# A change to a kernel

A Trainium2 kernel in raw Bass. Each change is traced through the code before it is run; then its result is given, and at the end why.

## The inputs

From the reference program:

~~~python
kernel_name = 'mk_flamingo_gated_d2_seqx_r4_6f9f0f'
~~~

The reference program's inputs, by name, type and shape:

~~~text
x: float32 [32, 256, 256]
ctx_1024: float32 [32, 256, 256]
mask_1x1xSxS2_fk1: float32 [1, 1, 256, 256]
g_xattn: float32 [2]
g_ffn: float32 [2]
L0_xattn_Wq: float32 [256, 256]
L0_xattn_bq: float32 [256]
L0_xattn_Wk: float32 [256, 256]
L0_xattn_bk: float32 [256]
L0_xattn_Wv: float32 [256, 256]
L0_xattn_bv: float32 [256]
L0_xattn_Wo: float32 [256, 256]
L0_xattn_bo: float32 [256]
L0_ffn_gate_w: float32 [64, 256]
L0_ffn_gate_b: float32 [64]
L0_ffn_w1: float32 [64, 176, 256]
L0_ffn_w2: float32 [64, 256, 176]
L0_ffn_w3: float32 [64, 176, 256]
L0_ffn_ws1: float32 [352, 256]
L0_ffn_ws2: float32 [256, 352]
L0_ffn_ws3: float32 [352, 256]
L1_xattn_W_Q: float32 [256, 1024]
L1_xattn_W_K: float32 [256, 1024]
L1_xattn_W_V: float32 [256, 1024]
L1_xattn_W_O: float32 [1024, 256]
L1_ffn_router_w: float32 [8, 256]
L1_ffn_w1: float32 [8, 256, 1024]
L1_ffn_b1: float32 [8, 1024]
L1_ffn_w2: float32 [8, 1024, 256]
L1_ffn_b2: float32 [8, 256]
~~~

## The kernel

This version passes the check below. Parts that the changes do not touch are left out, as marked.

~~~python
from contextlib import ExitStack
import concourse.bass as bass
from concourse import mybir
# ... lines 4 to 9 stand in the diff
P = 128
BATCH, S, D = 32, 256, 256
ST = S // P
DC = D // P
HEADS = 16
DEPTH = D // HEADS
# ... lines 16 to 21 stand in the diff
BIG_SLOT = 1.0e6
E0, TOPK, CAP0, I0 = 64, 6, 128, 176
SI = 2 * I0
SI_CHUNKS = [(0, 128), (128, 128), (256, SI - 256)]
I0_CHUNKS = [(0, 128), (128, I0 - 128)]
DK = 64
HD = HEADS * DK
# ... lines 29 to 34 left out
def after(eng, sem, value, alone=None):
    if isinstance(value, int) and value <= 0:
        return
    eng.wait_ge(sem, value)
    if alone is not None and not isinstance(value, int):
        eng.sem_inc(alone, 1)
class Chain:
    def __init__(self, eng, sem, size, step, alone=None):
        self.eng, self.sem, self.size, self.base, self.count = eng, sem, size, step * size, 0
        self.alone = alone
# ... lines 45 to 47 left out
    def wait(self):
        after(self.eng, self.sem, self.base + self.count, self.alone)
    def end(self):
        assert self.count == self.size, (self.count, self.size)
class Fills:
    def __init__(self, per, present):
        self.per, self.present = per, present
    def upto(self, turn, n, bank=None):
        if not isinstance(turn, int):
            step = self.per if bank is None else self.per // 2
            return turn * step + (self.upto(1, n, bank) - step)
        return sum(self.present(r, m) and (r < turn or m <= n) and bank in (None, m % 2)
                   for r in range(-1, turn + 1) for m in range(self.per))
def tiles(ap):
    return ap.rearrange("(t p) d -> p t d", p=P)
def attention_and_router(nc, sb, psum, sem, io, dram, keep, NB):
    wq, wk, wv, wo = (sb(n, [P, DC, D]) for n in ("wq", "wk", "wv", "wo"))
    gate_w = sb("gate_w", [P, DC, E0])
    ws1, ws3 = sb("ws1", [P, DC, SI]), sb("ws3", [P, DC, SI])
    ws2 = sb("ws2", [P, 3, D])
    bq, bk = sb("bq", [P, DC]), sb("bk", [P, DC])
# ... lines 69 to 79 stand in the diff
    expert_base = sb("expert_base", [P, E0])
    x_in = sb("x_in", [P, ST, D])
    stats = sb("stats", [P, ST, 6])
    mv = sb("mv", [P, ST, 2])
    var_eps = sb("var_eps", [P, ST])
    rstd = sb("rstd", [P, ST])
    xln = sb("xln", [P, ST, D])
# ... lines 87 to 95 stand in the diff
    probsT = sb("probsT", [P, 2 * PACK, ST, S])
    oT = sb("oT", [P, 2, S])
    inv_sum = sb("inv_sum", [P, 2, ST, PACK])
    attn = sb("attn", [P, ST, D])
    attnT = sb("attnT", [P, DC, S])
    xr = sb("xr", [P, ST, D])
    stats2 = sb("stats2", [P, ST, 6])
    mv2 = sb("mv2", [P, ST, 2])
    var_eps2 = sb("var_eps2", [P, ST])
    rstd2 = sb("rstd2", [P, ST])
    xf = sb("xf", [P, ST, D])
# ... lines 107 to 131 left out
    ps_s = [psum(f"ps_s{i}") for i in range(2)]
    ps_t = [psum(f"ps_t{i}") for i in range(2)]
    ps_o = [psum(f"ps_o{i}") for i in range(2)]
    ps_m = [psum(f"ps_m{i}") for i in range(2)]
    s_const = sem("a_const_loaded")
    s_zero = sem("a_zeros_stored")
    s_x = sem("a_x_loaded")
    s_ctx = sem("a_ctx_loaded")
# ... lines 140 to 142 left out
    s_pc = sem("a_pool_consts")
    s_setup = sem("a_vector_setup")
    s_tanh = sem("a_tanh_ready")
    s_zset = sem("a_zero_rows_ready")
    v_waits, p_waits = sem("a_vector_waits"), sem("a_pool_waits")
    v_ln = sem("a_ln1_chain")
    p_rs1 = sem("a_rstd1_ready")
    p_rs1c = sem("a_rstd1_chain")
    v_xln = sem("a_xln_ready")
# ... lines 152 to 158 stand in the diff
    v_m = sem("a_scores_masked")
    a_e = sem("a_probs_ready")
    t_t = sem("a_probsT_in_psum")
    te = [sem("a_probsT_even_ready"), sem("a_probsT_odd_ready")]
    t_pv = sem("a_pv_done")
    a_o, t_o = sem("a_oT_ready"), sem("a_o_in_psum")
    v_inv = sem("a_inv_sum")
    v_on = sem("a_attn_ready")
# ... lines 167 to 170 left out
    v_st = sem("a_ln2_chain")
    p_rs2 = sem("a_rstd2_ready")
    p_rs2c = sem("a_rstd2_chain")
# ... lines 174 to 192 left out
    GROUPS = HEADS // PACK
    N_CONST = 16
    with nc.Block() as block:
        @block.sync
        def _(sp):
            for dst, src in ((wq, io["wq"]), (wk, io["wk"]), (wv, io["wv"]), (wo, io["wo"]),
                             (gate_w, io["gate_w"]), (ws1, io["ws1"]), (ws3, io["ws3"])):
                sp.dma_start(dst[:], src.rearrange("(c p) n -> p c n", p=P)).then_inc(s_const, 16)
            sp.dma_start(ws2[:, 0:2, :], io["ws2"][0:256].rearrange("(c p) n -> p c n", p=P)).then_inc(s_const, 16)
            sp.dma_start(ws2[0:SI - 256, 2, :], io["ws2"][256:SI]).then_inc(s_const, 16)
            sp.dma_start(bq[:], io["bq"].rearrange("(c p) -> p c", p=P), allow_slow_non_contiguous=True).then_inc(s_const, 16)
            sp.dma_start(bk[:], io["bk"].rearrange("(c p) -> p c", p=P), allow_slow_non_contiguous=True).then_inc(s_const, 16)
            sp.dma_start(bv[:], io["bv"].rearrange("(a n) -> a n", a=1).broadcast_to([P, D])).then_inc(s_const, 16)
            sp.dma_start(bo[:], io["bo"].rearrange("(a n) -> a n", a=1).broadcast_to([P, D])).then_inc(s_const, 16)
            sp.dma_start(gate_b[:], io["gate_b"].rearrange("(a n) -> a n", a=1).broadcast_to([P, E0])).then_inc(s_const, 16)
            sp.dma_start(mask[:], tiles(io["mask"])).then_inc(s_const, 16)
            sp.dma_start(keep["gates"][:], io["gates"].rearrange("(a n) -> a n", a=1).broadcast_to([P, 4])).then_inc(s_const, 16)
            sp.dma_start(x_in[:], tiles(io["x"][0])).then_inc(s_x, 16)
            sp.dma_start(ctxT[:], tiles(io["ctxT"][0])).then_inc(s_ctx, 16)
            sp.dma_start(xr[:], tiles(io["x"][0])).then_inc(s_xr, 16)
            sp.wait_ge(s_zset, 1)
# ... lines 214 to 240 stand in the diff
        def _(pool):
            pool.memset(zero_rows[:], 0.0).then_inc(s_zset, 1)
            pool.memset(ident[:], 0.0).then_inc(s_pc, 1)
            pool.memset(upper[:], 1.0).then_inc(s_pc, 1)
# ... lines 245 to 256 stand in the diff
                               pattern=[[1, P]], channel_multiplier=-1).then_inc(s_pc, 1)
            def rsqrt(b, mv_, var_eps_, rstd_, chain, stats_done, stats_size, ready):
                after(pool, stats_done, (b + 1) * stats_size, alone=p_waits)
                pool.tensor_scalar(var_eps_[:], mv_[:, :, 1], EPS, None, ALU.add).then_inc(chain, 1)
                pool.wait_ge(chain, b + 1)
                pool.tensor_tensor(rstd_[:], var_eps_[:], minus_half[:], ALU.pow).then_inc(ready, 1)
            def bias_residual(p):
                pool.wait_ge(s_xr, (p + 1) * 16)
                if isinstance(p, int) and p == 0:
                    pool.wait_ge(s_setup, 3)
                for t in range(ST):
                    ins = pool.tensor_tensor(xr[:, t, :], xr[:, t, :], bo[:], ALU.add)
                ins.then_inc(p_xr, 1)
            def scatter(p):
                for t in range(ST):
                    pool.wait_ge(t_pos, p + 1)
                    if t:
                        pool.wait_ge(p_seen, ST * p + t)
                    pool.tensor_tensor(seen[:], seen[:], chosen[:, t, :], ALU.add).then_inc(p_seen, 1)
                after(pool, v_slot, p + 1, alone=p_waits)
                if isinstance(p, int) and p == 0:
                    pool.wait_ge(s_zero, 16 * 8)
                for t in range(ST):
                    for k in range(TOPK):
                        pool.indirect_dma_start(
# ... lines 282 to 317 stand in the diff
                for t in range(ST):
                    c.done(dve.bn_stats(stats[:, t, :], x_in[:, t, :]))
                c.wait()
                for t in range(ST):
                    c.done(dve.bn_aggr(mv[:, t, :], stats[:, t, :]))
                c.wait()
                c.end()
            def layernorm1_apply(b):
                dve.wait_ge(p_rs1, b + 1)
                after(dve, t_xln, b)
                for t in range(ST):
# ... lines 329 to 345 stand in the diff
            def mask_and_max(b, i):
                after(dve, t_s, HEADS * b + i + 1, alone=v_waits)
                after(dve, a_e, HEADS * b + i - 3, alone=v_waits)
                for t in range(ST):
                    ins = dve.tensor_tensor_reduce(
                        out=neg_s[:, i % 4, t, :], in0=ps_s[i % 2][:, t * S:(t + 1) * S], in1=mask[:, t, :],
                        scale=-1.0, scalar=HUGE, op0=ALU.add, op1=ALU.min, accum_out=neg_max[:, i % 4, t:t + 1])
                ins.then_inc(v_m, 1)
            def probsT_evac(b, i):
                dve.wait_ge(t_t, HEADS * b + i + 1)
                after(dve, t_pv, GROUPS * b + i // PACK - 1)
                dve.tensor_copy(probsT[:, i % (2 * PACK), :, :], ps_t[1][:, :]).then_inc(te[1], 1)
            def normalise(b, g):
                dve.wait_ge(t_o, GROUPS * b + g + 1)
# ... lines 360 to 362 left out
                dve.reciprocal(inv_sum[:, g % 2, :, :], o[:, :, :, DEPTH]).then_inc(v_inv, 1)
                dve.wait_ge(v_inv, GROUPS * b + g + 1)
                dve.tensor_tensor(attn[:, :, g * PACK * DEPTH:(g + 1) * PACK * DEPTH].rearrange("p t (h e) -> p t h e", e=DEPTH),
                                  o[:, :, :, 0:DEPTH],
                                  inv_sum[:, g % 2, :, :].unsqueeze(3).broadcast_to([P, ST, PACK, DEPTH]),
                                  ALU.mult).then_inc(v_on, 1)
            def add_attention(p):
                dve.wait_ge(t_wo, p + 1)
                dve.wait_ge(p_xr, p + 1)
                dve.scalar_tensor_tensor(out=xr[:], in0=ps_m[1][:, :], scalar=tanh_g[:, 0:1], in1=xr[:],
                                         op0=ALU.mult, op1=ALU.add).then_inc(v_x1, 1)
                c = Chain(dve, v_st, 4, p, alone=v_waits)
# ... lines 375 to 382 left out
            def layernorm2(p):
                dve.wait_ge(p_rs2, p + 1)
# ... lines 385 to 461 left out
            def ffn_at(p, i):
# ... lines 463 to 478 left out
                    add_shared(p)
                if i == 12:
                    number_slots(p)
                    pick_weights(0)
# ... lines 483 to 494 stand in the diff
                        probsT_evac(b, i - 2)
                    if i >= 7 and i % PACK == 3:
                        normalise(b, (i - 7) // PACK)
# ... lines 498 to 523 stand in the diff
                    act.activation(xlnT[:], ps_m[0][:, :], ACT.Copy).then_inc(a_xln, 1)
# ... lines 525 to 537 stand in the diff
                after(act, t_t, HEADS * b + i - 3)
                for t in range(ST):
                    ins = act.activation(probs[:, i % 4, t, :], neg_s[:, i % 4, t, :], ACT.Exp,
                                         bias=neg_max[:, i % 4, t:t + 1], scale=-1.0)
                ins.then_inc(a_e, 1)
            def probsT_evac(b, i):
                act.wait_ge(t_t, HEADS * b + i + 1)
                after(act, t_pv, GROUPS * b + i // PACK - 1)
                act.activation(probsT[:, i % (2 * PACK), :, :], ps_t[0][:, :], ACT.Copy).then_inc(te[0], 1)
            def oT_evac(b, g):
                act.wait_ge(t_pv, GROUPS * b + g + 1)
                after(act, t_o, GROUPS * b + g - 1)
                act.activation(oT[:, g % 2, :], ps_o[g % 2][:, 0:S], ACT.Copy).then_inc(a_o, 1)
            def ffn_at(p, i):
                if p is None:
                    return
                if i == 0:
                    act.wait_ge(t_ot, p + 1)
                    act.activation(attnT[:], ps_m[0][:, :], ACT.Copy).then_inc(a_ot, 1)
                if i == 5:
                    act.wait_ge(t_xf, p + 1)
                    act.activation(xfT[:], ps_m[0][:, :], ACT.Copy).then_inc(a_xf, 1)
                if i == 6:
                    act.wait_ge(v_rm, p + 1)
                    for t in range(ST):
                        ins = act.activation(r_exp[:, t, :], ps_m[1][:, t * E0:(t + 1) * E0], ACT.Exp,
                                             bias=r_negmax[:, t:t + 1], accum_out=r_sum[:, t:t + 1])
                    ins.then_inc(a_r, 1)
                if i in (7, 8, 9):
# ... lines 567 to 569 left out
                    act.activation(th[0:n, ic % 2, :], ps_m[ic % 2][0:n, 0:S], ACT.Tanh, scale=0.5).then_inc(a_th, 1)
            def batch(b, p, last):
                for i in range(STEPS):
                    if 1 <= i < HEADS + 1:
                        exponentials(b, i - 1)
                    if 2 <= i < HEADS + 2 and i % 2 == 0:
                        probsT_evac(b, i - 2)
                    if i >= 6 and i % PACK == 2:
# ... lines 578 to 597 stand in the diff
                        ins = pe.transpose(dst[:, c * S + t * P:c * S + (t + 1) * P], src[:, t, c * P:(c + 1) * P], ident[:])
                return ins
            def project(b, part):
                if part == 0:
                    pe.wait_ge(v_xln, b + 1)
                    transposed(ps_m[0], xln).then_inc(t_xln, 1)
                if part == 1:
                    pe.wait_ge(a_xln, b + 1)
                    for c in range(DC):
                        for k in range(DC):
                            ins = pe.matmul(ps_m[1][:, c * S:(c + 1) * S], wq[:, k, c * P:(c + 1) * P], xlnT[:, k, :],
                                            start=(k == 0), stop=(k == DC - 1))
                    ins.then_inc(t_q, 1)
                if part == 2:
                    pe.wait_ge(s_ctx, (b + 1) * 16)
                    for c in range(DC):
                        for k in range(DC):
                            ins = pe.matmul(ps_m[0][:, c * S:(c + 1) * S], wk[:, k, c * P:(c + 1) * P], ctxT[:, k, :],
                                            start=(k == 0), stop=(k == DC - 1))
                    ins.then_inc(t_k, 1)
                if part == 3:
                    pe.wait_ge(a_q, b + 1)
                    for t in range(ST):
                        for k in range(DC):
# ... lines 622 to 633 stand in the diff
                after(pe, te[i % 2], HEADS // 2 * b + i // 2)
                for k in range(ST):
                    for t in range(ST):
# ... lines 637 to 643 stand in the diff
                    pe.wait_ge(v_v, b + 1)
                after(pe, v_on, GROUPS * b + g - 1)
# ... lines 646 to 652 stand in the diff
                pe.wait_ge(a_o, GROUPS * b + g + 1)
                for t in range(ST):
                    ins = pe.transpose(ps_o[g % 2][:, S + t * P:S + (t + 1) * P], oT[:, g % 2, t * P:(t + 1) * P], ident[:])
                ins.then_inc(t_o, 1)
            def ffn_at(p, i):
                if p is None:
                    return
                if i == 0:
                    pe.wait_ge(v_on, GROUPS * (p + 1))
                    transposed(ps_m[0], attn).then_inc(t_ot, 1)
                if i == 1:
                    pe.wait_ge(a_ot, p + 1)
                    for t in range(ST):
                        for k in range(DC):
                            ins = pe.matmul(ps_m[1][:, t * D:(t + 1) * D], attnT[:, k, t * P:(t + 1) * P], wo[:, k, :],
                                            start=(k == 0), stop=(k == DC - 1))
                    ins.then_inc(t_wo, 1)
                if i == 5:
                    pe.wait_ge(v_xf, p + 1)
                    transposed(ps_m[0], xf).then_inc(t_xf, 1)
# ... lines 673 to 691 left out
                if i == 11:
                    pe.wait_ge(v_h, 3 * p + 3)
                    for t in range(ST):
                        for ic, (o, n) in enumerate(SI_CHUNKS):
                            ins = pe.matmul(ps_m[1][:, t * D:(t + 1) * D], hidden[0:n, ic, t * P:(t + 1) * P],
                                            ws2[0:n, ic, :], start=(ic == 0), stop=(ic == 2))
                    ins.then_inc(t_z, 1)
                if i == 12:
                    pe.wait_ge(v_ch, p + 1)
                    after(pe, p_seen, ST * p)
                    for t in range(ST):
                        o = ps_m[0][:, t * E0:(t + 1) * E0]
                        pe.matmul(o, ones[:], seen[:], start=True, stop=False)
                        if t:
# ... lines 706 to 735 stand in the diff
    RING = 4
    w1, w3 = sb("w1", [P, RING, DC, I0]), sb("w3", [P, RING, DC, I0])
    w2 = sb("w2", [P, RING, 2, D])
    rows = sb("rows", [P, RING, D])
    rowsT = sb("rowsT", [P, 2, DC, P])
# ... lines 741 to 743 left out
    y = sb("y", [P, 2, D])
# ... lines 745 to 763 left out
    with nc.Block() as block:
        @block.sync
        def _(sp):
            def load(e, r):
                if not (isinstance(e, int) and e < RING):
                    sp.wait_ge(t_y, e - (RING - 1))
                for dst, src in ((w1[:, r], io["w1"][e]), (w3[:, r], io["w3"][e])):
                    sp.dma_start(dst, src.rearrange("(c p) n -> p c n", p=P)).then_inc(s_w[r], 16)
                sp.dma_start(w2[:, r, 0, :], io["w2"][e, 0:P]).then_inc(s_w[r], 16)
                sp.dma_start(w2[0:I0 - P, r, 1, :], io["w2"][e, P:I0]).then_inc(s_w[r], 16)
                sp.dma_start(rows[:, r, :], dram["rows"][bass.ds(e * CAP0, CAP0), :] if not isinstance(e, int)
                             else dram["rows"][e * CAP0:(e + 1) * CAP0, :]).then_inc(s_w[r], 16)
# ... lines 776 to 858 left out
        def _(pool):
            def store(e, r):
                pool.wait_ge(a_y, e + 1)
                dst = dram["y"][e * CAP0:(e + 1) * CAP0, :] if isinstance(e, int) else dram["y"][bass.ds(e * CAP0, CAP0), :]
                pool.dma_start(dst, y[:, r % 2, :]).then_inc(s_y[r % 2], 16)
# ... lines 864 to 868 left out
def attention_and_top(nc, sb, psum, sem, io, dram, keep, NB):
# ... lines 870 to 877 left out
    stats, mv = sb("stats", [P, ST, 6]), sb("mv", [P, ST, 2])
    var_eps, rstd = sb("var_eps", [P, ST]), sb("rstd", [P, ST])
    xln, xlnT = sb("xln", [P, ST, D]), sb("xlnT", [P, DC, S])
    ctxT = sb("ctxT", [P, DC, S])
    qT, kT = sb("qT", [P, HD // P, S]), sb("kT", [P, HD // P, S])
    v = sb("v", [P, ST, HD])
    RING = 8
# ... lines 885 to 890 left out
    stats2, mv2 = sb("stats2", [P, ST, 6]), sb("mv2", [P, ST, 2])
    var_eps2, rstd2 = sb("var_eps2", [P, ST]), sb("rstd2", [P, ST])
# ... lines 893 to 897 left out
    ps_s = [psum(f"ps_c_s{i}") for i in range(4)]
    ps_o = [psum(f"ps_c_o{i}") for i in range(2)]
    ps_m = [psum(f"ps_c_m{i}") for i in range(2)]
    s_x, s_ctx = sem("c_x1_loaded"), sem("c_ctx_loaded")
# ... lines 902 to 904 left out
    v_waits, p_waits = sem("c_vector_waits"), sem("c_pool_waits")
    v_sl, v_add, v_comb = sem("c_slots_copied"), sem("c_rows_chain"), sem("c_x2_ready")
    v_ln, p_rs, p_rsc, v_xln = sem("c_ln_chain"), sem("c_rstd"), sem("c_rstd_chain"), sem("c_xln_ready")
    t_fill = sem("c_fill_in_psum")
    ev = [sem("c_even_fill_ready"), sem("c_odd_fill_ready")]
    t_s, v_m, a_e = sem("c_scores_in_psum"), sem("c_max_ready"), sem("c_probs_ready")
    v_inv, v_vs = sem("c_inv_sums"), sem("c_v_scaled")
    t_pv = sem("c_pv_done")
    ot = [sem("c_attnT_even_ready"), sem("c_attnT_odd_ready")]
    p_x2 = sem("c_x2_kept")
    v_st, p_rs2, p_rs2c, v_xn = sem("c_ln2_chain"), sem("c_rstd2"), sem("c_rstd2_chain"), sem("c_xn_ready")
# ... lines 916 to 920 left out
    F_K, F_V = 2, 6
    F_XLNT, F_WO, F_Q = 10, 11, 12
# ... lines 923 to 927 left out
    def empty(n, copy):
        bank = ps_m[n % 2]
        src = bank[:, :].rearrange("p (c s) -> p c s", c=2)
# ... lines 931 to 935 left out
    with nc.Block() as block:
        @block.sync
        def _(sp):
            sp.dma_start(ctxT[:], tiles(io["ctxT"][0])).then_inc(s_ctx, 16)
# ... lines 940 to 942 left out
            def loads(b):
                sp.wait_ge(v_comb, b + 1)
                sp.dma_start(x1[:], tiles(dram["x1"][b + 1])).then_inc(s_x, 16)
                sp.wait_ge(t_fill, upto(b - 1, F_V + 3))
                sp.dma_start(ctxT[:], tiles(io["ctxT"][b + 1])).then_inc(s_ctx, 16)
# ... lines 948 to 964 left out
        def _(pool):
# ... lines 966 to 968 left out
            def rsqrt(b, mv_, var_eps_, rstd_, chain, stats_done, ready):
                after(pool, stats_done, (b + 1) * 4, alone=p_waits)
                pool.tensor_scalar(var_eps_[:], mv_[:, :, 1], EPS, None, ALU.add).then_inc(chain, 1)
                pool.wait_ge(chain, b + 1)
                pool.tensor_tensor(rstd_[:], var_eps_[:], minus_half[:], ALU.pow).then_inc(ready, 1)
# ... lines 974 to 987 left out
            def batch(b, p, last):
                keep_x2(b)
                if p is not None:
                    rsqrt(p, mv2, var_eps2, rstd2, p_rs2c, v_st, p_rs2)
                if not last:
                    gather(b + 1)
                    rsqrt(b + 1, mv, var_eps, rstd, p_rsc, v_ln, p_rs)
# ... lines 995 to 1003 left out
        def _(dve):
# ... lines 1005 to 1036 left out
            def layernorm1(b):
                dve.wait_ge(p_rs, b + 1)
                after(dve, t_fill, upto(b - 2, F_XLNT) if not (isinstance(b, int) and b == 0) else 0)
                for t in range(ST):
                    ins = dve.tensor_scalar(xln[:, t, :], x2[:, t, :], mv[:, t, 0:1], rstd[:, t:t + 1],
                                            ALU.subtract, ALU.mult)
                ins.then_inc(v_xln, 1)
# ... lines 1044 to 1075 left out
            def tail_at(p, i):
# ... lines 1077 to 1084 left out
                if i == 8:
# ... lines 1086 to 1088 left out
                    for t in range(ST):
                        dst = gate_all[:, t, p * E1:(p + 1) * E1] if isinstance(p, int) else gate_all[:, t, bass.ds(p * E1, E1)]
                        ins = dve.tensor_scalar(dst, r_exp[:, t, :], r_inv[:, t:t + 1], None, ALU.mult)
                    ins.then_inc(v_gate, 1)
            def batch(b, p, last):
# ... lines 1094 to 1167 left out
            def batch(b, p, last):
                for i in range(STEPS):
                    if i < HEADS:
                        exponentials(b, i)
                    if i >= 5 and i % 4 == 1:
                        c = (i - 5) // 2
                        act.wait_ge(t_pv, PAIRS * b + c + 1)
                        act.activation(attnT[:, c, :], ps_o[0][:, 0:S], ACT.Copy).then_inc(ot[0], 1)
                    tail_at(p, i)
                    if not last and i >= HEADS:
                        fill_evac(b, F_K + 2 * (i - HEADS))
                if not last:
                    for n in (F_V + 2, F_XLNT, F_Q, F_Q + 2):
                        fill_evac(b, n)
# ... lines 1182 to 1191 left out
        def _(pe):
# ... lines 1193 to 1198 left out
            def fill(b, n):
# ... lines 1200 to 1225 left out
                else:
                    w, x, first = (wq, xlnT, F_Q) if n >= F_Q else (wk, ctxT, F_K)
# ... lines 1228 to 1237 left out
            def head_scores(b, i):
                c, r = i // 2, DK * (i % 2)
                if i % 4 == 0:
                    n = i // 4
                    for first in (F_K, F_Q):
                        pe.wait_ge(ev[n % 2], upto(b - 1, first + n, n % 2))
                after(pe, a_e, HEADS * b + i - 3)
                for k in range(ST):
                    ins = pe.matmul(ps_s[i % 4][:, k * S:(k + 1) * S], kT[r:r + DK, c, k * P:(k + 1) * P],
                                    qT[r:r + DK, c, :], start=True, stop=True)
                ins.then_inc(t_s, 1)
# ... lines 1249 to 1257 left out
            def batch(b, p, last):
                for i in range(STEPS):
                    if i < HEADS:
                        head_scores(b, i)
                    if p is not None and i == 4:
                        fill(b, F_XNT)
                    if p is not None and i == 6:
                        fill(b, F_ROUTER)
                    if not last and i >= HEADS:
                        fill(b, F_K + 2 * (i - HEADS))
                        fill(b, F_K + 2 * (i - HEADS) + 1)
                    if i >= 4 and i % 2 == 0:
                        pair_values(b, (i - 4) // 2)
                if not last:
                    for n in (F_V + 2, F_V + 3, F_XLNT):
                        fill(b, n)
                fill(b, F_WO)
                if not last:
                    for n in range(F_Q, F_Q + 4):
                        fill(b, n)
# ... lines 1278 to 1344 left out
def expert_choice(nc, sb, psum, sem, io, out, dram, keep, NB):
# ... lines 1346 to 1360 left out
    ps_m = [psum(f"ps_d_m{i}") for i in range(2)]
# ... lines 1362 to 1364 left out
    p_waits = sem("d_pool_waits")
# ... lines 1366 to 1375 left out
    TOKENS = {1: (1, 0, 0), 2: (1, 0, 1), 4: (1, 1, 0), 6: (1, 1, 1),
# ... lines 1377 to 1389 left out
    def part(buf, g, u):
# ... lines 1391 to 1398 left out
    def empty(n, copy):
        bank = ps_m[n % 2]
        if n in TOKENS:
            half, u, c = TOKENS[n]
            return copy(tokT[:, c, u, half * HALF:(half + 1) * HALF], bank[:, 0:HALF])
        g, u = GATES[n] if n in GATES else RESULTS[n]
        return copy(part(gatedT if n in GATES else y, g, u), bank[0:GS, :].rearrange("p (c s) -> p c s", c=2))
    with nc.Block() as block:
        @block.sync
        def _(sp):
# ... lines 1409 to 1419 left out
            def store(p):
                sp.wait_ge(ev[1], upto(p + 1, 5, 1))
                sp.dma_start(pair_of(out, p), x3[:]).then_inc(s_out, 16)
                sp.wait_ge(s_out, 16 * (p + 1))
# ... lines 1424 to 1434 left out
        def _(pool):
            pool.iota(slot_id[:], [[1, CAP1]], base=1, channel_multiplier=0,
                      allow_small_or_imprecise_dtypes=True).then_inc(p_const, 1)
# ... lines 1438 to 1530 left out
        def _(pe):
            def fill(q, n):
                after(pe, ev[n % 2], upto(q, n, n % 2) - 1)
                bank = ps_m[n % 2]
                if n in TOKENS:
                    half, u, c = TOKENS[n]
# ... lines 1537 to 1606 left out
def build(nc, io, out, NB=BATCH, NE=E0, debug=None):
    with ExitStack() as whole:
        stage_name = ["all"]
        def tensor(stack):
            return lambda name, shape, dt=F32: stack.enter_context(nc.sbuf_tensor(f"{stage_name[0]}_{name}", shape, dt))
        def bank(stack):
            return lambda name: stack.enter_context(nc.psum_tensor(name, [P, 512], F32))
        def sem(name):
            return whole.enter_context(nc.semaphore(name))
        dram = debug or {}
        for name, shape in (("x1", (BATCH, S, D)), ("rows", (E0 * CAP0, D)), ("y", (E0 * CAP0, D)),
# ... lines 1618 to 1623 stand in the diff
            "slots_all": sb("slots_all", [P, BATCH * ST, 8], U32), "w_all": sb("w_all", [P, BATCH * ST, 8]),
        }
        with ExitStack() as stage:
            stage_name[0] = "a"
            attention_and_router(nc, tensor(stage), bank(stage), sem, io, dram, keep, NB)
# ... lines 1629 to 1632 left out
        with ExitStack() as layer1_attention:
# ... lines 1634 to 1637 left out
            keep["c_wo"] = c_sb("c_wo", [P, HD // P, D])
            keep["router_w"] = c_sb("router_w", [P, DC, E1])
            with ExitStack() as stage:
                stage_name[0] = "b"
                experts(nc, tensor(stage), bank(stage), sem, io, dram, keep, NE)
            with ExitStack() as stage:
                stage_name[0] = "c"
                attention_and_top(nc, tensor(stage), bank(stage), sem, io, dram, keep, NB)
        keep["pos_all"] = sb("pos_all", [P, ST, BATCH * E1])
        with ExitStack() as stage:
            stage_name[0] = "e"
            choose_tokens(nc, tensor(stage), bank(stage), sem, io, dram, keep, NB)
        with ExitStack() as stage:
            stage_name[0] = "d"
            expert_choice(nc, tensor(stage), bank(stage), sem, io, out, dram, keep, NB)
# ... lines 1653 to 1673 left out
    arrays, io = {}, {}
# ... lines 1675 to 1677 left out
        io[name] = nc.dram_tensor(f"{name}_in", a.shape, _mybir.dt.from_np(a.dtype), kind="ExternalInput").ap()
# ... lines 1679 to 1682 left out
~~~

## The check

Each version is built for the chip and then run in the instruction-level simulator with its race detector on. The run must end, and the outputs must be finite and agree with the reference within bounds. A version can fail by a data race, a semaphore race, a deadlock, NaN or inf, wrong values, a read of memory that it has not written, or a refusal by the build. The simulator fills memory that was never written with NaN and refuses most reads of bytes that still belong to an earlier tile.

## Change 1, to the kernel above

~~~diff
--- before.py
+++ after.py
@@ -4,6 +4,7 @@
 F32 = mybir.dt.float32
 U32 = mybir.dt.uint32
 I32 = mybir.dt.int32
+BF16 = mybir.dt.bfloat16
 ALU = mybir.AluOpType
 ACT = mybir.ActivationFunctionType
 AX = mybir.AxisListType.X
@@ -16,6 +17,9 @@
 HPC = P // DEPTH
 PACK = 4
 PAD = P // PACK
+PARTS = 3
+PRODUCTS = [(0, 0), (0, 1), (1, 0), (1, 1), (0, 2), (2, 0)]
+STACK = len(PRODUCTS) * DEPTH
 NEG = -1.0e9
 EPS = 1e-5
 HUGE = 3.0e38
@@ -69,11 +73,6 @@
     bv, bo = sb("bv", [P, D]), sb("bo", [P, D])
     gate_b = sb("gate_b", [P, E0])
     mask = sb("mask", [P, ST, S])
-    row_id = sb("row_id", [P, 1], I32)
-    head_row_i = sb("head_row_i", [P, 1], I32)
-    head_row = sb("head_row", [P, 1])
-    head_id = sb("head_id", [P, HPC])
-    head_scale = sb("head_scale", [P, HPC])
     upper = sb("upper", [P, P])
     ones = sb("ones", [P, P])
     minus_half = sb("minus_half", [P, 2])
@@ -87,9 +86,11 @@
     xlnT = sb("xlnT", [P, DC, S])
     ctxT = sb("ctxT", [P, DC, S])
     q = sb("q", [P, DC, S])
-    qm = sb("qm", [P, 4, S])
     kT = sb("kT", [P, DC, S])
-    vx = sb("vx", [P, ST, HEADS * PAD])
+    rest = sb("rest", [P, DC, S])
+    parts = {"q": sb("q_parts", [P, PARTS, DC, S], BF16), "k": sb("k_parts", [P, PARTS, DC, S], BF16)}
+    stack = {"q": sb("q_stack", [P, 2, HEADS, S], BF16), "k": sb("k_stack", [P, 2, HEADS, S], BF16)}
+    vx = sb("vx", [P, 2, ST, HEADS * PAD])
     neg_s = sb("neg_s", [P, 4, ST, S])
     neg_max = sb("neg_max", [P, 4, ST])
     probs = sb("probs", [P, 4, ST, S])
@@ -152,7 +153,9 @@
     t_xln = sem("a_xlnT_in_psum")
     a_xln = sem("a_xlnT_ready")
     t_q = sem("a_q_in_psum")
-    a_q, v_q = sem("a_q_ready"), sem("a_head_q_ready")
+    a_q = sem("a_q_ready")
+    p_rest, p_mid, p_parts = sem("a_rest_ready"), sem("a_middle_ready"), sem("a_parts_ready")
+    s_parts, s_stack = sem("a_parts_stored"), sem("a_stack_loaded")
     t_k, a_k = sem("a_k_in_psum"), sem("a_k_ready")
     t_v, v_v = sem("a_v_in_psum"), sem("a_v_ready")
     t_s = sem("a_scores_in_psum")
@@ -214,27 +217,50 @@
             for i in range(8):
                 sp.dma_start(dram["rows"][i * 1024:(i + 1) * 1024].rearrange("(p r) d -> p r d", p=P),
                              zero_rows[:]).then_inc(s_zero, 16)
-            def loads(b):
-                sp.wait_ge(v_xln, b + 1)
-                sp.dma_start(x_in[:], tiles(io["x"][b + 1])).then_inc(s_x, 16)
-                sp.wait_ge(t_v, b + 1)
-                sp.dma_start(ctxT[:], tiles(io["ctxT"][b + 1])).then_inc(s_ctx, 16)
+            def load(b):
+                sp.wait_ge(v_xln, b)
+                sp.dma_start(x_in[:], tiles(io["x"][b])).then_inc(s_x, 16)
+                sp.wait_ge(t_v, b)
+                sp.dma_start(ctxT[:], tiles(io["ctxT"][b])).then_inc(s_ctx, 16)
+            def restack(b, u):
+                for i, name in enumerate(("q", "k")):
+                    sp.wait_ge(p_parts, 2 * b + i + 1)
+                    if not (isinstance(b, int) and b == 0):
+                        sp.wait_ge(s_stack, 16 * 2 * len(PRODUCTS) * b)
+                    sp.dma_start(dram["parts"][i].rearrange("a (c p) s -> p a c s", p=P), parts[name][:]).then_inc(s_parts, 16)
+                sp.wait_ge(s_parts, 32 * (b + 1))
+                if not (isinstance(b, int) and b < 2):
+                    sp.wait_ge(t_s, HEADS * (b - 1))
+                for i, name in enumerate(("q", "k")):
+                    for g, product in enumerate(PRODUCTS):
+                        sp.dma_start(stack[name][g * DEPTH:(g + 1) * DEPTH, u, :, :],
+                                     dram["parts"][i, product[i]].rearrange("(h d) s -> d h s", d=DEPTH)).then_inc(s_stack, 16)
             def store(p):
                 sp.wait_ge(v_z, p + 1)
                 sp.dma_start(tiles(dram["x1"][p]), xr[:]).then_inc(s_store, 16)
                 sp.wait_ge(s_store, (p + 1) * 16)
             def residual(b):
                 sp.dma_start(xr[:], tiles(io["x"][b])).then_inc(s_xr, 16)
-            loads(0)
-            loads(1)
-            store(0)
-            residual(1)
-            with sp.Fori(2, NB - 1) as b:
-                loads(b)
-                store(b - 1)
-                residual(b)
-            store(NB - 2)
-            residual(NB - 1)
+            def batch(b, u, last):
+                if last > 0:
+                    restack(b + 1, 1 - u)
+                if not (isinstance(b, int) and b == 0):
+                    store(b - 1)
+                    residual(b)
+                if last > 2:
+                    load(b + 3)
+            load(1)
+            restack(0, 0)
+            load(2)
+            batch(0, 0, 3)
+            batch(1, 1, 3)
+            with sp.Fori(1, NB // 2 - 2) as half:
+                batch(half * 2, 0, 3)
+                batch(half * 2 + 1, 1, 3)
+            batch(NB - 4, 0, 3)
+            batch(NB - 3, 1, 2)
+            batch(NB - 2, 0, 1)
+            batch(NB - 1, 1, 0)
             store(NB - 1)
             sp.wait_ge(s_zero, 16 * 8)
         @block.gpsimd
@@ -245,12 +271,9 @@
             pool.memset(ones[:], 1.0).then_inc(s_pc, 1)
             pool.memset(seen[:], 0.0).then_inc(s_pc, 1)
             pool.memset(minus_half[:], -0.5).then_inc(s_pc, 1)
-            pool.iota(row_id[:], [[0, 1]], base=0, channel_multiplier=1).then_inc(s_pc, 1)
             pool.iota(expert_base[:], [[CAP0, E0]], base=0, channel_multiplier=0,
                       allow_small_or_imprecise_dtypes=True).then_inc(s_pc, 1)
-            pool.iota(head_id[:], [[1, HPC]], base=0, channel_multiplier=0,
-                      allow_small_or_imprecise_dtypes=True).then_inc(s_pc, 1)
-            pool.wait_ge(s_pc, 8)
+            pool.wait_ge(s_pc, 6)
             pool.affine_select(out=ident[:], in_=ident[:], compare_op=ALU.not_equal, fill=1.0, base=0,
                                pattern=[[-1, P]], channel_multiplier=1).then_inc(s_pc, 1)
             pool.affine_select(out=upper[:], in_=upper[:], compare_op=ALU.is_ge, fill=0.0, base=0,
@@ -282,36 +305,57 @@
                             out=dram["rows"], out_offset=bass.IndirectOffsetOnAxis(ap=slots[:, t, k:k + 1], axis=0),
                             in_=xf[:, t, :], in_offset=None,
                             bounds_check=E0 * CAP0 - 1, oob_is_err=False).then_inc(s_scat, 16)
-            def ffn(p, last=False):
-                bias_residual(p)
-                rsqrt(p, mv2, var_eps2, rstd2, p_rs2c, v_st, 4, p_rs2)
-                if not last:
-                    rsqrt(p + 2, mv, var_eps, rstd, p_rs1c, v_ln, 4, p_rs1)
-                scatter(p)
-            rsqrt(0, mv, var_eps, rstd, p_rs1c, v_ln, 4, p_rs1)
-            rsqrt(1, mv, var_eps, rstd, p_rs1c, v_ln, 4, p_rs1)
-            ffn(0)
-            with pool.Fori(2, NB - 1) as b:
-                ffn(b - 1)
-            ffn(NB - 2, last=True)
-            ffn(NB - 1, last=True)
+            def split(b):
+                for i, (name, src, ready) in enumerate((("q", q, a_q), ("k", kT, a_k))):
+                    n, part = 2 * b + i, parts[name]
+                    after(pool, ready, b + 1, alone=p_waits)
+                    if not (isinstance(b, int) and b == 0 and i == 0):
+                        after(pool, p_parts, n, alone=p_waits)
+                    pool.tensor_tensor(rest[:], src[:], part[:, 0], ALU.subtract).then_inc(p_rest, 1)
+                    after(pool, p_rest, n + 1, alone=p_waits)
+                    pool.tensor_copy(part[:, 1], rest[:]).then_inc(p_mid, 1)
+                    after(pool, p_mid, n + 1, alone=p_waits)
+                    pool.tensor_tensor(part[:, 2], rest[:], part[:, 1], ALU.subtract).then_inc(p_parts, 1)
+            def ln1(b):
+                rsqrt(b, mv, var_eps, rstd, p_rs1c, v_ln, 4, p_rs1)
+            def batch(b, last):
+                first = isinstance(b, int) and b == 0
+                if not first:
+                    bias_residual(b - 1)
+                    rsqrt(b - 1, mv2, var_eps2, rstd2, p_rs2c, v_st, 4, p_rs2)
+                if last > 0:
+                    split(b + 1)
+                if last > 1:
+                    ln1(b + 2)
+                if not first:
+                    scatter(b - 1)
+            ln1(0)
+            split(0)
+            ln1(1)
+            batch(0, 2)
+            batch(1, 2)
+            with pool.Fori(2, NB - 2) as b:
+                batch(b, 2)
+            batch(NB - 2, 1)
+            batch(NB - 1, 0)
+            bias_residual(NB - 1)
+            rsqrt(NB - 1, mv2, var_eps2, rstd2, p_rs2c, v_st, 4, p_rs2)
+            scatter(NB - 1)
             pool.wait_ge(s_scat, 16 * ST * TOPK * NB)
         @block.vector
         def _(dve):
             dve.wait_ge(s_const, 16 * N_CONST)
-            dve.wait_ge(s_pc, 10)
+            dve.wait_ge(s_pc, 8)
             dve.memset(vx[:], 0.0).then_inc(s_setup, 1)
             dve.memset(biased[:], -HUGE).then_inc(s_setup, 1)
             dve.wait_ge(s_tanh, 1)
             dve.tensor_scalar(bo[:], bo[:], tanh_g[:, 0:1], None, ALU.mult).then_inc(s_setup, 1)
             dve.tensor_scalar(mask[:], mask[:], NEG, None, ALU.mult).then_inc(s_setup, 1)
-            dve.tensor_scalar(head_row_i[:], row_id[:], DEPTH.bit_length() - 1, None, ALU.logical_shift_right).then_inc(s_setup, 1)
+            dve.tensor_scalar(bq[:], bq[:], DEPTH ** -0.5, None, ALU.mult).then_inc(s_setup, 1)
             dve.wait_ge(s_setup, 5)
-            dve.memset(vx[:, :, :].rearrange("p t (h e) -> p (t h) e", e=PAD)[:, :, DEPTH], 1.0).then_inc(s_setup, 1)
-            dve.tensor_copy(head_row[:], head_row_i[:]).then_inc(s_setup, 1)
+            for u in range(2):
+                dve.memset(vx[:, u].rearrange("p t (h e) -> p (t h) e", e=PAD)[:, :, DEPTH], 1.0).then_inc(s_setup, 1)
             dve.wait_ge(s_setup, 7)
-            dve.tensor_scalar(head_scale[:], head_id[:], head_row[:, 0:1], DEPTH ** -0.5, ALU.is_equal, ALU.mult).then_inc(s_setup, 1)
-            dve.wait_ge(s_setup, 8)
             def layernorm1(b):
                 c = Chain(dve, v_ln, 4, b, alone=v_waits)
                 dve.wait_ge(s_x, (b + 1) * 16)
@@ -329,17 +373,13 @@
                     ins = dve.tensor_scalar(xln[:, t, :], x_in[:, t, :], mv[:, t, 0:1], rstd[:, t:t + 1],
                                             ALU.subtract, ALU.mult)
                 ins.then_inc(v_xln, 1)
-            def head_q(b, i):
-                if i == 0:
-                    dve.wait_ge(a_q, b + 1)
-                after(dve, t_s, HEADS * b + i - 3)
-                dve.tensor_scalar(qm[:, i % 4, :], q[:, i // HPC, :], head_scale[:, i % HPC:i % HPC + 1], None,
-                                  ALU.mult).then_inc(v_q, 1)
-            def v_evac(b):
+            def v_evac(b, u):
                 dve.wait_ge(t_v, b + 1)
+                if not (isinstance(b, int) and b < 2):
+                    after(dve, t_pv, GROUPS * (b - 1))
                 for t in range(ST):
                     ins = dve.tensor_tensor(
-                        vx[:, t, :].rearrange("p (h e) -> p h e", e=PAD)[:, :, 0:DEPTH],
+                        vx[:, u, t, :].rearrange("p (h e) -> p h e", e=PAD)[:, :, 0:DEPTH],
                         ps_m[1][:, t * D:(t + 1) * D].rearrange("p (h e) -> p h e", e=DEPTH),
                         bv[:].rearrange("p (h e) -> p h e", e=DEPTH), ALU.add)
                 ins.then_inc(v_v, 1)
@@ -483,12 +523,8 @@
                 if i == 13:
                     pick_weights(1)
                     finish_slots(p)
-            def batch(b, p, last):
-                head_q(b, 0)
-                head_q(b, 1)
+            def batch(b, u, p, last):
                 for i in range(STEPS):
-                    if i + 2 < HEADS:
-                        head_q(b, i + 2)
                     if i < HEADS:
                         mask_and_max(b, i)
                     if 2 <= i < HEADS + 2 and i % 2 == 1:
@@ -498,26 +534,29 @@
                     ffn_at(p, i)
                     if not last:
                         if i == 9:
-                            layernorm1(b + 1)
-                        if i == 13:
-                            layernorm1_apply(b + 1)
+                            layernorm1(b + 2)
+                        if i == 15:
+                            layernorm1_apply(b + 2)
                         if i == STEPS - 1:
-                            v_evac(b + 1)
-            layernorm1(0)
-            layernorm1_apply(0)
-            v_evac(0)
-            batch(0, None, False)
-            batch(1, 0, False)
-            with dve.Fori(2, NB - 1) as b:
-                batch(b, b - 1, False)
-            batch(NB - 1, NB - 2, True)
+                            v_evac(b + 2, u)
+            for b in range(2):
+                layernorm1(b)
+                layernorm1_apply(b)
+                v_evac(b, b)
+            batch(0, 0, None, False)
+            batch(1, 1, 0, False)
+            with dve.Fori(1, NB // 2 - 1) as half:
+                batch(half * 2, 0, half * 2 - 1, False)
+                batch(half * 2 + 1, 1, half * 2, False)
+            batch(NB - 2, 0, NB - 3, True)
+            batch(NB - 1, 1, NB - 2, True)
             for i in range(HEADS):
                 ffn_at(NB - 1, i)
         @block.scalar
         def _(act):
             act.wait_ge(s_const, 16 * N_CONST)
             act.activation(tanh_g[:], keep["gates"][:], ACT.Tanh).then_inc(s_tanh, 1)
-            act.wait_ge(s_setup, 8)
+            act.wait_ge(s_setup, 7)
             def project_evac(b, part):
                 if part == 0:
                     act.wait_ge(t_xln, b + 1)
@@ -525,13 +564,16 @@
                     return
                 if part == 1:
                     act.wait_ge(t_q, b + 1)
-                    after(act, v_q, HEADS * b)
-                dst, bank, bias, ready = (q, ps_m[1], bq, a_q) if part == 1 else (kT, ps_m[0], bk, a_k)
-                if part == 2:
+                    after(act, p_parts, 2 * b)
+                    after(act, s_parts, 32 * b)
+                    dst, bank, bias, scale, ready, high = q, ps_m[1], bq, DEPTH ** -0.5, a_q, parts["q"]
+                else:
                     act.wait_ge(t_k, b + 1)
+                    dst, bank, bias, scale, ready, high = kT, ps_m[0], bk, 1.0, a_k, parts["k"]
                 for c in range(DC):
-                    ins = act.activation(dst[:, c, :], bank[:, c * S:(c + 1) * S], ACT.Identity,
-                                         bias=bias[:, c:c + 1], scale=1.0)
+                    act.activation(dst[:, c, :], bank[:, c * S:(c + 1) * S], ACT.Identity, bias=bias[:, c:c + 1], scale=scale)
+                    ins = act.activation(high[:, 0, c, :], bank[:, c * S:(c + 1) * S], ACT.Identity,
+                                         bias=bias[:, c:c + 1], scale=scale)
                 ins.then_inc(ready, 1)
             def exponentials(b, i):
                 act.wait_ge(v_m, HEADS * b + i + 1)
@@ -578,20 +620,22 @@
                         oT_evac(b, (i - 6) // PACK)
                     ffn_at(p, i)
                     if not last and 0 <= i - HEADS < 3:
-                        project_evac(b + 1, i - HEADS)
-            for part in range(3):
-                project_evac(0, part)
+                        project_evac(b + 2, i - HEADS)
+            for b in range(2):
+                for part in range(3):
+                    project_evac(b, part)
             batch(0, None, False)
             batch(1, 0, False)
-            with act.Fori(2, NB - 1) as b:
+            with act.Fori(2, NB - 2) as b:
                 batch(b, b - 1, False)
+            batch(NB - 2, NB - 3, True)
             batch(NB - 1, NB - 2, True)
             for i in range(HEADS):
                 ffn_at(NB - 1, i)
         @block.tensor
         def _(pe):
             pe.wait_ge(s_const, 16 * N_CONST)
-            pe.wait_ge(s_pc, 10)
+            pe.wait_ge(s_pc, 8)
             def transposed(dst, src):
                 for c in range(DC):
                     for t in range(ST):
@@ -622,12 +666,11 @@
                             ins = pe.matmul(ps_m[1][:, t * D:(t + 1) * D], ctxT[:, k, t * P:(t + 1) * P], wv[:, k, :],
                                             start=(k == 0), stop=(k == DC - 1))
                     ins.then_inc(t_v, 1)
-            def head_scores(b, i):
-                pe.wait_ge(v_q, HEADS * b + i + 1)
+            def head_scores(b, u, i):
                 after(pe, v_m, HEADS * b + i - 1)
                 for t in range(ST):
-                    ins = pe.matmul(ps_s[i % 2][:, t * S:(t + 1) * S], qm[:, i % 4, t * P:(t + 1) * P],
-                                    kT[:, i // HPC, :], start=True, stop=True)
+                    ins = pe.matmul(ps_s[i % 2][:, t * S:(t + 1) * S], stack["q"][0:STACK, u, i, t * P:(t + 1) * P],
+                                    stack["k"][0:STACK, u, i, :], start=True, stop=True)
                 ins.then_inc(t_s, 1)
             def head_transpose(b, i):
                 pe.wait_ge(a_e, HEADS * b + i + 1)
@@ -637,7 +680,7 @@
                         ins = pe.transpose(ps_t[i % 2][:, k * S + t * P:k * S + (t + 1) * P],
                                            probs[:, i % 4, t, k * P:(k + 1) * P], ident[:])
                 ins.then_inc(t_t, 1)
-            def group_values(b, g):
+            def group_values(b, u, g):
                 for parity in range(2):
                     pe.wait_ge(te[parity], HEADS // 2 * b + PACK // 2 * (g + 1))
                 if g == 0:
@@ -646,7 +689,7 @@
                 for k in range(ST):
                     for j in range(PACK):
                         h = g * PACK + j
-                        ins = pe.matmul(ps_o[g % 2][j * PAD:(j + 1) * PAD, 0:S], vx[:, k, h * PAD:(h + 1) * PAD],
+                        ins = pe.matmul(ps_o[g % 2][j * PAD:(j + 1) * PAD, 0:S], vx[:, u, k, h * PAD:(h + 1) * PAD],
                                         probsT[:, h % (2 * PACK), k, :], start=(k == 0), stop=(k == ST - 1))
                 ins.then_inc(t_pv, 1)
             def group_turn(b, g):
@@ -706,30 +749,37 @@
                             pe.matmul(o, ones[:], chosen[:, 0, :], start=False, stop=False)
                         ins = pe.matmul(o, upper[:], chosen[:, t, :], start=False, stop=True)
                     ins.then_inc(t_pos, 1)
-            def batch(b, p, last):
-                pe.wait_ge(a_k, b + 1)
-                pe.wait_ge(v_v, b + 1)
+            def batch(b, u, p, last):
+                pe.wait_ge(s_stack, 16 * 2 * len(PRODUCTS) * (b + 1))
                 for i in range(STEPS):
                     if i < HEADS:
-                        head_scores(b, i)
+                        head_scores(b, u, i)
                     if 2 <= i < HEADS + 2:
                         head_transpose(b, i - 2)
                     if i >= 6 and i % PACK == 2:
-                        group_values(b, (i - 6) // PACK)
+                        group_values(b, u, (i - 6) // PACK)
                     if i >= 7 and i % PACK == 3:
                         group_turn(b, (i - 7) // PACK)
                     ffn_at(p, i)
                     if not last and i >= HEADS:
                         if i == HEADS and p is not None:
                             pe.wait_ge(v_slot, p + 1)
-                        project(b + 1, i - HEADS)
+                        project(b + 2, i - HEADS)
             for part in range(4):
                 project(0, part)
-            batch(0, None, False)
-            batch(1, 0, False)
-            with pe.Fori(2, NB - 1) as b:
-                batch(b, b - 1, False)
-            batch(NB - 1, NB - 2, True)
+            pe.wait_ge(v_v, 1)
+            pe.wait_ge(a_k, 1)
+            for part in range(4):
+                project(1, part)
+            pe.wait_ge(v_v, 2)
+            pe.wait_ge(a_k, 2)
+            batch(0, 0, None, False)
+            batch(1, 1, 0, False)
+            with pe.Fori(1, NB // 2 - 1) as half:
+                batch(half * 2, 0, half * 2 - 1, False)
+                batch(half * 2 + 1, 1, half * 2, False)
+            batch(NB - 2, 0, NB - 3, True)
+            batch(NB - 1, 1, NB - 2, True)
             for i in range(HEADS):
                 ffn_at(NB - 1, i)
 def experts(nc, sb, psum, sem, io, dram, keep, NE):
@@ -1618,6 +1668,7 @@
                             ("x3", (BATCH, S, D)), ("x3n", (BATCH, S, D))):
             if name not in dram:
                 dram[name] = nc.dram_tensor(f"{name}_scratch", shape, F32).ap()
+        dram["parts"] = nc.dram_tensor("parts_scratch", (2, PARTS, D, S), BF16).ap()
         sb = tensor(whole)
         keep = {
             "ident": sb("ident", [P, P]), "gates": sb("gates", [P, 4]), "tanh_g": sb("tanh_g", [P, 4]),
~~~

### Trace

1. Hunks in order.
- Constants: BF16, PARTS=3, six PRODUCTS, STACK=96.
- Buffers: the row_id/head_* tiles and `qm` go. `rest`, `q_parts`/`k_parts`, `q_stack`/`k_stack` (two slots u) come, and `vx` gets two slots.
- Semaphores: `v_q` goes; `p_rest`, `p_mid`, `p_parts`, `s_parts`, `s_stack` come.
- SP: `load`, `restack`, and `batch` over pairs.
- Pool: six constants, `split`, and `ln1` two batches ahead.
- DVE: setup counts to 7, `head_q` goes, `v_evac(b, u)`, projection work for b+2.
- ACT: q and k are each written in fp32 and as a bf16 high part, for b+2.
- PE: scores read `stack`; the waits at batch start change; `project(b + 2, ...)`.
- DRAM: `parts` scratch.

2. Constant counts. Pool increments `s_pc` for ident, upper, ones, seen, minus_half, expert_base: 6, matching `wait_ge(s_pc, 6)`. Two affine_selects make 8, and DVE and PE wait 8. DVE `s_setup`: vx, biased, bo, mask, bq make 5, two ones-memsets make 7, and ACT waits 7. These agree.

3. Do the operands fit? `stack[name][g*16:(g+1)*16, u, :, :]` is [16,16,256]; the source `"(h d) s -> d h s"` with d=16 is the same shape. The matmul reads partitions 0:96 of both operands, all 96 written by g=0..5 before `s_stack` reaches 192(b+1). The parts store is [128,3,2,256] on both sides; on the DRAM side a (stride 65536) and c (stride 32768, count 2) merge. Both operands are bf16 in SBUF and the output is fp32 in one half of a bank. GpSimd touches only SBUF here. Legal by the rules known.

4. Is the arithmetic right? rest = q - high, middle = bf16(rest), low = bf16(rest - middle). The six products omit only terms of about 2^-24 and smaller. `bq` is scaled by DEPTH**-0.5 and so is the PSUM value, so q is scaled once. Values hold.

5. Reuse of q and the parts. ACT at part 1 of batch b waits `p_parts` 2b and `s_parts` 32b. For b=1 that is 2 and 32: split(0) has finished and both stores have landed. Pool's writes of middle and low follow `a_q`/`a_k`, which lie behind those waits. DRAM parts are overwritten only after `s_stack` 192b. The stack slot for b is rewritten after `t_s` 16(b-1), the last scores of b-2. `vx` slot u waits `t_pv` 4(b-1), which covers b-2. These orders hold.

6. Does a cycle of waits exist? Prologue: PE project(0), ACT evac, Pool ln1(0), split(0), ln1(1). SP's load(1) needs v_xln 1 and t_v 1, then restack(0) needs p_parts 2. PE project(1) needs v_xln 2, from ln1(1). ACT's evac of q for 1 needs s_parts 32, from restack(0). Middle batch b: PE needs s_stack of b, issued in SP batch b-1. load(b+2), also in SP batch b-1, needs t_v b+2 from the end of PE batch b-1. ln1(b+2) stands before scatter(b-1) on Pool and needs DVE step 9 of batch b. Last batches: load stops at NB-1, and split(NB-1) falls in batch NB-2. No cycle found.

7. Removed PE waits. The old batch began with `pe.wait_ge(a_k, b + 1)` and `pe.wait_ge(v_v, b + 1)`, when the latest projection was for b. They therefore also released `ps_m[0]` and `ps_m[1]` to the FFN work. The new batch begins with `s_stack` of b, while the latest projection is now for b+1. What frees the banks?

8. Concrete trip, end of batch(0) and start of batch(1).
- PE i=18: project(2, 2) writes `ps_m[0]` and increments `t_k` to 3.
- PE i=19: group_turn waits `a_o` 4; project(2, 3) waits `a_q` 3, writes `ps_m[1]`, `t_v` to 3.
- ACT i=18: first oT_evac(0,3) gives `a_o` 4, then project_evac(2, 2) waits `t_k` 3 and reads `ps_m[0]` in four activations; only the last gives `a_k` 3.
- PE batch(1): waits `s_stack` 384, which is restack(1) and needs `a_k` 2 only. head_scores(1,0) waits `v_m` 15. Then ffn_at(0,0): `pe.wait_ge(v_on, GROUPS * (p + 1))` with value 4, and `transposed(ps_m[0], attn)`.

9. Can `v_on` 4 carry the missing order? DVE normalise(0,3) waits `t_o` 4, which needs `a_o` 4. ACT issues that before the k evacuation, so nothing there implies `a_k` 3. Nor does `a_q` 3, which precedes it on ACT. `t_k` orders PE before ACT, not ACT before the next write. SP's route carries only batch 1. Hence ACT's reads of `ps_m[0]` and PE's transposes into `ps_m[0]` are unordered. The Trainium skill's PSUM page says two engines in one bank and quadrant at once raise a collision, and that the bank must be guarded by a semaphore.

10. Same question for `ps_m[1]`. DVE v_evac(2, 0) stands after normalise(0,3) at i=19 and gives `v_v` 3. PE ffn_at(0,1) waits `a_ot` 1, reached through `v_on` 4 and ACT, then writes `ps_m[1]`. head_scores(1,1) waits `v_m` 16, which precedes v_evac. The `v_v` wait printed in group_values is for b+1, here 2, and comes at i=6. So this pair is unordered too.

11. The prologue has explicit `wait_ge(v_v, 2)` and `wait_ge(a_k, 2)`, so it is safe. Batch(0) has p None, so the first exposure is batch(1), and every later batch with a projection behind it repeats it. The SBUF growth is roughly 40 KiB; the full total cannot be formed from the printed lines.

12. Weighing. Copies, counts and the wait graph close. The FFN's reuse of both `ps_m` banks lost its release, first `ps_m[0]` between ACT's k evacuation for b+2 and PE's attention transpose. The missing edge exists on every schedule, so a race detector should report it. A space or semaphore refusal is a lesser possibility.

Verdict before the run: it fails with a data race (chance of passing: 6 in 100).

### Result

The version failed with a data race.

~~~text
PsumBankConflict: PSUM bank conflict (core 0): PE WRITE(ps_m0) and the earlier Activation READ(ps_m0) both use PSUM bank 6, partitions 0-31, and nothing orders them: the earlier instruction is Activation instruction #72 and engine PE is only synchronized with Activation instructions through #68.
Prior Instruction I-2398 : ACT Activation out=[dt.bfloat16@a_k_parts_set+256:[[1536, 128], [1, 256]]] in=[dt.float32@ps_m0_set+256:[[512, 128], [1, 256]], dt.float32@a_bk_set+1:[[2, 128], [1, 1]], 1, 0] func=ActivationFunctionType.Identity  update:S[a_k_ready]++1
Current Instruction I-3238 :  PE Matmult wait:S[a_attn_ready]>=4 out=[dt.float32@ps_m0_set:[[512, 128], [1, 128]]] in=[dt.float32@all_ident_set:[[128, 128], [1, 128]], dt.float32@a_attn_set:[[512, 128], [1, 128]]] start_tensor_calc=True stop_tensor_calc=True is_transpose=True tile_size=(128, 128) tile_position=(0, 0) 
~~~

## Trying a fix

Steps 8 and 9 found this fault: Activation instruction #72 is the last k evacuation, with `update:S[a_k_ready]++1`, while the PE transpose into `ps_m0` waits only `a_attn_ready` >= 4. Step 10 gives the twin on `ps_m[1]`. Both releases must return after each projection, as in the prologue.

~~~diff
--- before.py
+++ after.py
@@ -766,4 +766,7 @@
                             pe.wait_ge(v_slot, p + 1)
                         project(b + 2, i - HEADS)
+                if not last:
+                    pe.wait_ge(v_v, b + 3)
+                    pe.wait_ge(a_k, b + 3)
             for part in range(4):
                 project(0, part)
~~~

Batch b projects b+2, so count b+3 on `a_k` and `v_v` covers every evacuation before the next FFN writes. `not last` stops the counts at NB. All work behind both increments is issued before these waits: `t_v` b+3, and `t_pv` 4(b+1) for the `vx` slot, so no cycle appears. The main remaining risk is a second fault hidden by the first, in the new parts or stack path or in left-out lines. Chance of passing: 86 in 100.

The patched version passed the check.

The run confirms that the patch clears the reported conflict and that the check finds no further fault behind it; the patched version was not run on a chip. It cures the fault. The two waits were run only together, so the `v_v` one is not proven alone. The cost is overlap: the next `head_scores` cannot start before both evacuations. By the printed code, waits before the first FFN writes of `ps_m[0]` and `ps_m[1]` would keep that overlap; that form was not run.

## Why change 1 failed

A TensorE write and a ScalarE read may not share a PSUM bank and quadrant at once: the Trainium skill's PSUM page. The old batch-start waits on `a_k` and `v_v` kept this rule, because they covered the newest projection. On a chip that overlap raises `PSUM_COLLISION` and can give wrong data; nothing prevents it, though whether it occurs in a given run was not run.

The trace in hindsight. The forecast of a data race was right. Steps 7 to 9 decided it, and they hold: step 7 asked what frees the banks, step 8 named the two accesses, and step 9 showed that no wait carries the missing order. Step 8 takes 20 steps per batch, though the line that sets `STEPS` is not printed. Step 10's second fault, `v_evac(2, 0)` against the write of `ps_m[1]` in `ffn_at(0, 1)`, follows from the code but was not reported; the patched version orders it through `v_v`. Steps 2 to 6 closed operands, values, counts and waits; the patched version keeps those parts and adds only two waits on PE.

To carry over. When a pipeline is deepened by one batch and a wait at the batch's start is replaced, list each PSUM bank that the old wait also released, and check that some wait now covers the evacuation of the newest projection, not only the batch being consumed.
